# A change to a kernel

A Trainium2 kernel in raw Bass. Each change is traced through the code before it is run; then its result is given, and at the end why.

## The inputs

From the reference program:

~~~python
kernel_name = 'mk_decoder_preln_d2_seqx_r4_5f9f77'
~~~

The reference program's inputs, by name, type and shape:

~~~text
x: float32 [8, 112, 512]
ctx_2048: float32 [8, 375, 512]
mask_BxS2_ik0: int32 [8, 375]
mask_BxS2_bk0: bool [8, 375]
L0_attn_wq: float32 [512, 512]
L0_attn_bq: float32 [512]
L0_attn_wk: float32 [512, 512]
L0_attn_bk: float32 [512]
L0_attn_wv: float32 [512, 512]
L0_attn_bv: float32 [512]
L0_attn_wo: float32 [512, 512]
L0_attn_bo: float32 [512]
L0_xattn_Wq: float32 [512, 512]
L0_xattn_bq: float32 [512]
L0_xattn_Wk: float32 [512, 512]
L0_xattn_bk: float32 [512]
L0_xattn_Wv: float32 [512, 512]
L0_xattn_bv: float32 [512]
L0_xattn_Wo: float32 [512, 512]
L0_xattn_bo: float32 [512]
L0_xattn_ln_gamma: float32 [512]
L0_xattn_ln_beta: float32 [512]
L0_xattn_residual_scale: float32 []
L0_ffn_ln1_w: float32 [512]
L0_ffn_ln2_w: float32 [512]
L0_ffn_Wq: float32 [512, 4096]
L0_ffn_Wk: float32 [512, 512]
L0_ffn_Wv: float32 [512, 512]
L0_ffn_Wo: float32 [4096, 512]
L0_ffn_Wr: float32 [512, 32]
L0_ffn_expert_bias: float32 [32]
L0_ffn_Wg: float32 [32, 512, 256]
L0_ffn_Wu: float32 [32, 512, 256]
L0_ffn_Wd: float32 [32, 256, 512]
L0_ffn_Wsg: float32 [512, 256]
L0_ffn_Wsu: float32 [512, 256]
L0_ffn_Wsd: float32 [256, 512]
L1_attn_Wq: float32 [512, 512]
L1_attn_Wk: float32 [512, 512]
L1_attn_Wv: float32 [512, 512]
L1_attn_Wo: float32 [512, 512]
L1_attn_learnable_bias: float32 [32, 256]
L1_attn_softmax_offset: float32 [32]
L1_xattn_norm_w: float32 [512]
L1_xattn_wq: float32 [512, 512]
L1_xattn_wk: float32 [512, 512]
L1_xattn_wv: float32 [512, 512]
L1_xattn_wo: float32 [512, 512]
L1_xattn_wg: float32 [512, 512]
L1_ffn_w_gate: float32 [2048, 512]
L1_ffn_w_up: float32 [2048, 512]
L1_ffn_w_down: float32 [512, 2048]
~~~

## The kernel

This version passes the check below. Parts that the changes do not touch are left out, as marked.

~~~python
from collections import namedtuple
from contextlib import ExitStack, contextmanager
import numpy as np
import concourse.bass as bass
from concourse import mybir
F32 = mybir.dt.float32
F32R = mybir.dt.float32r
BF16 = mybir.dt.bfloat16
I32 = mybir.dt.int32
U8 = mybir.dt.uint8
ALU = mybir.AluOpType
ACT = mybir.ActivationFunctionType
AX_X = mybir.AxisListType.X
P = 128
B, S, D = 8, 112, 512
KC = D // P
T = B * S
NH = 2
HB = B // NH
HT = T // NH
S2 = 375
CK = 3
CW = S2 // CK
# ... lines 24 to 26 left out
E_MOE, TOPK, EI = 32, 8, 256
# ... lines 28 to 33 left out
HR = D + E_MOE
EW = 2 * KC * EI + NC * D
FFN = 2048
NG = 4
GQ = 8
# ... lines 39 to 48 left out
for _name, _w in (("count", P), ("before", S), ("steps", 2 * E_MOE), ("blocks", T // P), ("token", B), ("spare", 1)):
    MCONSTS[_name] = (_at, _w)
    _at += _w
NMCONST = _at
ROWS = {}
_at = 0
for _name, _w in (("a_bv", D), ("a_bo", D), ("x_bv", D), ("x_bo", D), ("gamma", D), ("beta", D),
                  ("ln1_w", D), ("ln2_w", D), ("norm_w", D), ("expert_bias", E_MOE),
                  ("offset", 32), ("res_scale", 1)):
# ... lines 58 to 63 stand in the diff
    def sem(n):
        taken.append(nc.alloc_semaphore(f"{name}_{n}"))
        return taken[-1]
    yield sem
    nc.clear_and_free_semaphores(taken)
    nc.all_engine_barrier()
class Early:
# ... lines 71 to 73 left out
    def add(self, src, raw, hi, lo):
        for pieces, piece in ((self.srcs, src), (self.raws, raw), (self.his, hi), (self.los, lo)):
            pieces.append(piece)
    def load(self, sp, loaded):
        for src, raw in zip(self.srcs, self.raws):
            sp.dma_start(raw, src).then_inc(loaded, 16)
    def split_high(self, act, loaded, hi_done):
        act.wait_ge(loaded, 16 * len(self.raws))
        for raw, hi in zip(self.raws, self.his):
            act.activation(hi, raw, ACT.Copy).then_inc(hi_done, 1)
    def split_low(self, pool, hi_done, lo_done):
        for n, (raw, hi, lo) in enumerate(zip(self.raws, self.his, self.los)):
            pool.wait_ge(hi_done, n + 1)
            pool.tensor_tensor(lo, raw, hi.bitcast(F32), ALU.subtract).then_inc(lo_done, 1)
def normalise(nc, g, name, src, kind, eps2=0.0, w=None, keep=None, early=None,
              first=False, ahead=()):
    with ExitStack() as ctx:
        def sb(n, shape):
            return ctx.enter_context(nc.sbuf_tensor(f"{name}_{n}", shape, F32))
        sem = ctx.enter_context(semaphores(nc, name))
# ... lines 94 to 96 left out
        stats = g.stats
# ... lines 98 to 103 left out
        stats_done, aggr_done, var_done, rstd_done, h_done = map(sem, ("stats", "aggr", "var", "rstd", "h"))
        ssq_done, ms_done, rrms_done, y_done = map(sem, ("ssq", "ms", "rrms", "y"))
        tr_done, hi_done, lo_done = map(sem, ("tr", "hi", "lo"))
        ready = h_done if kind == "ln" else y_done
        if early:
            early_in, early_hi, early_lo = map(sem, ("early_in", "early_hi", "early_lo"))
        block = ctx.enter_context(nc.Block())
        if early:
            @block.sync
            def _(sp):
                early.load(sp, early_in)
                for dst, src, arrived in ahead:
                    sp.dma_start(dst, src).then_inc(arrived, 16)
        @block.vector
        def _(dve):
            if kind != "rms":
                for b in range(B):
                    if first:
                        dve.bn_stats(stats[:, b, :], src[:, b, :]).then_inc(stats_done, 1)
                for b in range(B):
                    if first:
                        dve.wait_ge(stats_done, b + 1)
                    dve.bn_aggr(mv[:, b, :], stats[:, b, :]).then_inc(aggr_done, 1)
# ... lines 127 to 129 left out
                if kind == "ln_rms":
                    dve.tensor_tensor(ssq[:, :], rstd[:, :], rstd[:, :], ALU.mult).then_inc(ssq_done, 1)
# ... lines 132 to 189 left out
def mm3(pe, out, w_hi, w_lo, x_hi, x_lo, first, last):
    pe.matmul(out, w_hi, x_hi, start=first, stop=False)
    pe.matmul(out, w_hi, x_lo, start=False, stop=False)
    return pe.matmul(out, w_lo, x_hi, start=False, stop=last)
def project(nc, g, name, w_dram, M, out, weights, bias=None, scale=None, rope=None, value=None, also=None,
            early=None, meanwhile=None):
    with ExitStack() as ctx:
        def sb(n, shape, dt=F32):
            return ctx.enter_context(nc.sbuf_tensor(f"{name}_{n}", shape, dt))
        sem = ctx.enter_context(semaphores(nc, name))
        raw, w_hi, w_lo = weights
# ... lines 201 to 205 left out
            early_in, early_hi, early_lo = map(sem, ("early_in", "early_hi", "early_lo"))
        raw_in = [sem("raw_in0"), sem("raw_in1")]
# ... lines 208 to 210 left out
            turned = sb("turned", [P, 4, HT])
            cosd = sb("cosd", [P, 4, HT])
            swap_done, sin_done, cos_done = map(sem, ("swap", "sin", "cos"))
# ... lines 214 to 220 left out
        block = ctx.enter_context(nc.Block())
# ... lines 222 to 225 left out
        def tokens(ap):
            return ap.rearrange("p (b s) -> p b s", b=HB)
        def table(ap):
            return ap.unsqueeze(1).broadcast_to([P, HB, S])
# ... lines 230 to 255 left out
            def split_high(i, u):
                act.wait_ge(raw_in[u], 16 * i)
                act.activation(w_hi[:, u, :], raw[:, u, :], ACT.Copy).then_inc(hi_done, 1)
# ... lines 259 to 296 left out
            def split_low(i, u):
                pool.wait_ge(hi_done, 2 * i + u + 1)
                pool.tensor_tensor(w_lo[:, u, :], raw[:, u, :], w_hi[:, u, :].bitcast(F32),
                                   ALU.subtract).then_inc(lo_done, 1)
# ... lines 301 to 390 left out
def self_attention(nc, g, name, x, qT, kT, v, heads, scale, bias, wo_dram, tables_dram, wo_bias=None, sink=None, bias_in=None,
                   halves=None):
    SG = heads // 16
    N = B * SG
# ... lines 395 to 397 left out
        def sb(n, shape, dt=F32):
            return ctx.enter_context(nc.sbuf_tensor(f"{name}_{n}", shape, dt))
        sem = ctx.enter_context(semaphores(nc, name))
        wo = sb("wo", [P, KC, D])
        s_rows = sb("s_rows", [S, 2, 4, 4, NK])
        p_rows = sb("p_rows", [S, 2, 4, 4, NK])
        top = sb("top", [S, 2, 4, 4])
        pT = sb("pT", [NK, 4, 4, S])
# ... lines 406 to 413 left out
        ps_s, ps_t, ps_o, ps_y = g.bank[0:4], g.bank[4:6], g.bank[6], g.bank[7]
# ... lines 415 to 419 left out
        block = ctx.enter_context(nc.Block())
# ... lines 421 to 427 left out
        def _(sp):
            sp.dma_start(wo[:, :, :], wo_dram).then_inc(wo_in, 16)
            sp.dma_start(tables[:, :], tables_dram).then_inc(tables_in, 16)
# ... lines 431 to 450 left out
            def take_q(b):
                if b >= 2:
                    act.wait_ge(s_done, SG * (b - 1))
                for i in range(2):
                    act.activation(q_half[:, b % 2, i], qT[:, :, b * S:(b + 1) * S], ACT.Copy,
                                   scale=halves[:, i:i + 1]).then_inc(q_done, 1)
            def exponent(n, j):
                act.wait_ge(sub_done, 4 * n + j + 1)
                act.activation(p_rows[:, n % 2, j], p_rows[:, n % 2, j], ACT.Exp).then_inc(exp_done, 1)
# ... lines 460 to 509 left out
            def add(b):
                dve.wait_ge(y_done, b + 1)
                if wo_bias is not None:
                    dve.wait_ge(bo_done, b + 1)
                dve.tensor_tensor(x[:, b, :], ps_y[0:S, :], x[:, b, :], ALU.add).then_inc(add_done, 1)
# ... lines 515 to 582 left out
            def out_rows(b):
                pe.wait_ge(oT_done, b + 1)
                for k in range(KC):
                    y = pe.matmul(ps_y[0:S, :], oT[:, k, :], wo[:, k, :], start=(k == 0), stop=(k == KC - 1))
                y.then_inc(y_done, 1)
# ... lines 588 to 604 left out
def cross_attention(nc, g, name, x, qT, ctx_dram, context, w_hi, w_lo, wo_dram, kind, k_bias=None, v_bias=None,
# ... lines 606 to 609 left out
    with ExitStack() as ctx:
        def sb(n, shape, dt=F32):
            return ctx.enter_context(nc.sbuf_tensor(f"{name}_{n}", shape, dt))
        sem = ctx.enter_context(semaphores(nc, name))
# ... lines 614 to 616 left out
        kT = sb("kT", [P, 2, KC, S2P])
        v = sb("v", [CW, 2, CK, D])
        pT = sb("pT", [CW, 2, 4, CK, S])
# ... lines 620 to 627 left out
            stats = sb("stats", [S, 6])
# ... lines 629 to 635 left out
            p_rows = sb("p_rows", [S, 4, S2])
            n_top = sb("n_top", [S, H])
            den = sb("den", [S, 2, H])
            r_den = sb("r_den", [S, H])
# ... lines 640 to 643 left out
        ps_s, ps_kv, ps_o, ps_y = g.bank[0:4], g.bank[4:6], g.bank[6], g.bank[7]
        block = ctx.enter_context(nc.Block())
# ... lines 646 to 648 left out
        def _(sp):
            sp.dma_start(wo[:, :, :], wo_dram).then_inc(wo_in, 16)
            for b in range(1, B):
                if b > 1:
                    sp.wait_ge(c_lo_done, b - 1)
                sp.dma_start(c_raw[:, :, :], ctx_dram[b]).then_inc(c_in, 16)
        @block.gpsimd
        def _(pool):
            def split_low(b):
                pool.wait_ge(c_hi_done, b)
                pool.tensor_tensor(c_lo[b % 2][:, :, :], c_raw[:, :, :], c_hi[b % 2][:, :, :].bitcast(F32),
                                   ALU.subtract).then_inc(c_lo_done, 1)
# ... lines 661 to 680 left out
            def split_high(b):
                act.wait_ge(c_in, 16 * b)
                if b >= 2:
                    act.wait_ge(kv_mm, UN * (b - 1))
                act.activation(c_hi[b % 2][:, :, :], c_raw[:, :, :], ACT.Copy).then_inc(c_hi_done, 1)
# ... lines 686 to 856 left out
        def _(pe):
# ... lines 858 to 904 left out
            def turn(b, h):
                pe.wait_ge(exp_done, H * b + h + 1)
                for kc in range(CK):
                    t = pe.transpose(ps_s[h % 4][0:CW, kc * S:(kc + 1) * S], p_rows[:, h % 4, kc * CW:(kc + 1) * CW],
                                     g.const("ident")[0:S, 0:S])
                t.then_inc(t_done, 1)
            def values(b, c):
# ... lines 912 to 931 left out
                o.then_inc(pv_done, 1)
# ... lines 933 to 940 left out
            def out_rows(b):
                pe.wait_ge(oT_done, b + 1)
                for k in range(KC):
                    y = pe.matmul(ps_y[0:S, :], oT[:, k, :], wo[:, k, :], start=(k == 0), stop=(k == KC - 1))
                y.then_inc(y_done, 1)
# ... lines 946 to 960 left out
            def max_batch(b):
                for c in range(KC):
                    at = (0, 8, 12, 20)[c]
# ... lines 964 to 978 left out
                    project_part(b + 1, at + 2, at + 4)
                    if c + 1 < KC:
                        scores(b, c + 1)
                    values(b, c)
            project_part(0, 0, UN * KC)
            pe.wait_ge(wo_in, 16)
            if not clip:
                pe.wait_ge(one_set, 1)
            for b in range(B):
                if clip:
                    clip_batch(b)
                else:
                    max_batch(b)
# ... lines 992 to 1006 stand in the diff
        den = sb("den", [S, 2, 4])
# ... lines 1008 to 1164 stand in the diff
            return ctx.enter_context(nc.sbuf_tensor(f"{name}_{n}", shape, dt))
        sem = ctx.enter_context(semaphores(nc, name))
        mc = sb("consts", [P, NMCONST])
        y = sb("y", [S, B, D])
        hT = sb("hT", [P, KC, T])
        wr = sb("wr", [P, KC, E_MOE])
        shared = sb("shared", [P, EW])
# ... lines 1172 to 1175 left out
        scT = sb("scT", [E_MOE, T])
# ... lines 1177 to 1184 left out
        before = sb("before", [S, S], BF16)
# ... lines 1186 to 1190 left out
        first = sb("first", [S, E_MOE])
# ... lines 1192 to 1194 left out
        row = sb("row", [S, B, TOPK])
# ... lines 1196 to 1203 left out
        rows = sb("slot_rows", [P, 3, HR])
# ... lines 1205 to 1211 left out
        ps_gu, ps_a, ps_d, ps_t = g.bank[0:2], g.bank[2], g.bank[3:5], g.bank[5:7]
# ... lines 1213 to 1220 left out
        (consts_in, wr_in, shared_in, ring_in, rows_set, tail_set, share_set, sums_set) = map(sem, (
# ... lines 1222 to 1225 left out
        (zero_set, c16_done, aggr_done, sq_done, ms_done, rrms_done, y_done, tr_done, hT_done, x_done) = map(sem, (
            "zero", "c16", "aggr", "sq", "ms", "rrms", "y", "tr", "hT", "x"))
        (sc_done, scT_done, sct_done, sig_done, step, pos_done, nb_step, start_done, key_step, etab_mm, etab_done,
         or_done, list_done, idx_done) = map(sem, (
             "sc", "scT", "sct", "sig", "step", "pos", "nb_step", "start", "key_step", "etab_mm", "etab", "or",
             "list", "idx"))
        (gu_done, silu_done, prod_done, at_done, aT_done, dn_done, add_done) = map(sem, (
            "gu", "silu", "prod", "at", "aT", "dn", "add"))
        (bt_done, bT_done, yb_done) = map(sem, ("bt", "bT", "yb"))
        block = ctx.enter_context(nc.Block())
# ... lines 1236 to 1442 left out
            dve.tensor_copy(before[:, :], mconst("before")[0:S]).then_inc(c16_done, 1)
# ... lines 1444 to 1626 left out
        sem = ctx.enter_context(semaphores(nc, name))
# ... lines 1628 to 1630 left out
        block = ctx.enter_context(nc.Block())
# ... lines 1632 to 1634 left out
        def _(sp):
            for h in range(B // 2):
                sp.dma_start(x[:, 2 * h:2 * h + 2, :], pair(sums_dram[0], h)).then_inc(x_in[h], 16)
        @block.scalar
        def _(act):
            for h in range(B // 2):
                act.dma_start(t[:, 2 * h:2 * h + 2, :], pair(sums_dram[1], h)).then_inc(t_in[h], 16)
# ... lines 1642 to 1650 left out
def experts(nc, g, name, w_dram, E, acc, weights, shares_dram=None):
    U = NH * NC
    DT = NH * KC
    with ExitStack() as ctx:
        def sb(n, shape, dt=F32):
            return ctx.enter_context(nc.sbuf_tensor(f"{name}_{n}", shape, dt))
        sem = ctx.enter_context(semaphores(nc, name))
        raw, w_hi, w_lo = weights
# ... lines 1659 to 1665 left out
         zero) = map(sem, ("raw_in", "hi", "lo", "gu", "silu", "prod", "sh", "ah", "al", "d", "acc", "zero"))
        share_in = [sem("share_in0"), sem("share_in1")]
        block = ctx.enter_context(nc.Block())
# ... lines 1669 to 1693 left out
            def split_low(e, slot, i):
                pool.wait_ge(hi_done, NP_ * e + i + 1)
                pool.tensor_tensor(w_lo[:, slot, i * PW:(i + 1) * PW], raw[:, i * PW:(i + 1) * PW],
                                   w_hi[:, slot, i * PW:(i + 1) * PW].bitcast(F32), ALU.subtract).then_inc(lo_done, 1)
# ... lines 1698 to 1714 left out
            def split_high(e, slot, i):
                if i == 0:
                    act.wait_ge(raw_in, 16 * e)
                act.activation(w_hi[:, slot, i * PW:(i + 1) * PW], raw[:, i * PW:(i + 1) * PW], ACT.Copy).then_inc(hi_done, 1)
# ... lines 1719 to 1736 left out
            def add(e, t):
                for f in range(KC):
                    n = DT * e + KC * t + f
                    dve.wait_ge(d_done, n + 1 + D0)
                    dst = acc[:, f, t * HT:(t + 1) * HT]
                    dve.tensor_tensor(dst, ps_d[f][:, 0:HT], dst, ALU.add).then_inc(acc_done, 1)
# ... lines 1743 to 1764 left out
        def _(pe):
# ... lines 1766 to 1794 left out
            pe.sem_inc(d_done, D0)
            each_expert(pe, body)
            down(E - 1, (E - 1) % 2, 1)
def add_back(nc, g, name, x, acc, out=None):
    with semaphores(nc, name) as sem, nc.Block() as block:
        t_done, x_done, stored = map(sem, ("t", "x", "stored"))
        @block.tensor
        def _(pe):
            for b in range(B):
# ... lines 1804 to 1807 left out
                t.then_inc(t_done, 1)
        @block.vector
        def _(dve):
            for b in range(B):
                dve.wait_ge(t_done, b + 1)
                dve.tensor_tensor(x[:, b, :], g.bank[b % 4][0:S, :], x[:, b, :], ALU.add).then_inc(x_done, 1)
# ... lines 1814 to 1816 left out
        if out is not None:
            @block.sync
            def _(sp):
                for i in range(2):
                    sp.wait_ge(x_done, HB * (i + 1))
# ... lines 1822 to 1825 left out
def transposed(nc, g, name):
    with nc.sbuf_tensor(f"{name}_hT_hi", [P, KC, T], F32R) as hi, nc.sbuf_tensor(f"{name}_hT_lo", [P, KC, T], F32R) as lo:
        g.hT_hi, g.hT_lo = hi, lo
        yield
def flat(w):
    return w.rearrange("p i k n -> p (i k n)")
class Shared:
    pass
OutputNorm = namedtuple("OutputNorm", "rs bo_rs gamma beta")
def program(nc, a, out):
    with ExitStack() as ctx:
        def sb(n, shape, dt=F32):
            return ctx.enter_context(nc.sbuf_tensor(n, shape, dt))
# ... lines 1839 to 1849 stand in the diff
        y_valid = sb("y_valid", [CW, B * CK])
# ... lines 1851 to 1857 stand in the diff
        loaded = nc.alloc_semaphore("loaded")
# ... lines 1859 to 1864 stand in the diff
                sp.dma_start(x[:, :, :], a["x"].rearrange("b s d -> s b d")).then_inc(x_in, 16)
                sp.dma_start(consts[:, :], a["consts"]).then_inc(x_in, 16)
                sp.wait_ge(x_in, 32)
            @block.scalar
            def _(act):
                act.dma_start(pvec[:, :], a["pvec"]).then_inc(loaded, 16)
# ... lines 1871 to 1883 stand in the diff
                    dve.wait_ge(ready, 4)
                    dve.tensor_scalar(bo_rs[:, :], g.row("x_bo"), rs[:, 0:1], None, ALU.mult).then_inc(ready, 1)
                    dve.tensor_scalar(x_high[:, :], x_high[:, :], 50.0, None, ALU.subtract).then_inc(ready, 1)
        def weight_pair(st, name):
            return tuple(st.enter_context(nc.sbuf_tensor(f"{name}_{n}", [P, 2, KC * P], dt))
                         for n, dt in (("raw", F32), ("w_hi", F32R), ("w_lo", F32R)))
        def first_pair(w_dram, weights, reuses=False):
            return Early([w_dram[u] for u in range(2)], *([w[:, u, :] for u in range(2)] for w in weights), reuses)
        def context_parts(st, name):
            return tuple(st.enter_context(nc.sbuf_tensor(f"{name}_c_{n}", [P, KC, S2P], dt))
                         for n, dt in (("raw", F32), ("hi", F32R), ("lo", F32R)))
        def expert_weights(st, name):
            return (st.enter_context(nc.sbuf_tensor(f"{name}_raw", [P, EW], F32)),
                    st.enter_context(nc.sbuf_tensor(f"{name}_w_hi", [P, 2, EW], F32R)),
                    st.enter_context(nc.sbuf_tensor(f"{name}_w_lo", [P, 2, EW], F32R)))
        def first_expert(w_dram, weights):
            raw, w_hi, w_lo = weights
# ... lines 1901 to 1903 left out
        with ExitStack() as st:
            qk = st.enter_context(nc.sbuf_tensor("a_qk", [P, 2 * KC, T], F32))
            v = st.enter_context(nc.sbuf_tensor("a_v", [S, B, D], F32))
            with transposed(nc, g, "a"), ExitStack() as w:
                weights = weight_pair(w, "a")
# ... lines 1909 to 1912 left out
            causal = g.const("causal")[0:S].unsqueeze(1).broadcast_to([S, 4, S])
            self_attention(nc, g, "a_att", x, qk[:, 0:KC], qk[:, KC:2 * KC], v, 16, 32 ** -0.5, lambda sg, j: causal,
                           a["a_wo"], a["spread4"], wo_bias=g.row("a_bo")[0:S])
        with ExitStack() as st:
            q = st.enter_context(nc.sbuf_tensor("x_q", [P, KC, T], F32))
            kv_hi = st.enter_context(nc.sbuf_tensor("x_kv_hi", [P, 2, KC, D], F32R))
            kv_lo = st.enter_context(nc.sbuf_tensor("x_kv_lo", [P, 2, KC, D], F32R))
            context = context_parts(st, "x")
            with transposed(nc, g, "x"), ExitStack() as w:
                weights = weight_pair(w, "x")
                kv_raw = w.enter_context(nc.sbuf_tensor("x_kv_raw", [P, 2 * KC * D], F32))
                normalise(nc, g, "x_norm", x, "ln", early=first_pair(a["x_wq"], weights),
                          ahead=[(kv_raw[:, :], a["x_wkv"], x_kv_in),
                                 (context[0][:, :, :], a["ctxT"][0], x_ctx_in)])
                project(nc, g, "x_proj", a["x_wq"], KC, q, weights, bias=pvec[:, 8:12], scale=32 ** -0.5,
                        also=(a["x_wkv"], kv_raw, flat(kv_hi), flat(kv_lo), x_kv_in),
                        early=Early([a["ctxT"][0]], *([c[:, :, :]] for c in context), arrived=x_ctx_in))
            cross_attention(nc, g, "x_att", x, q, a["ctxT"], context, kv_hi, kv_lo, a["x_wo"], "clip", k_bias=pvec[:, 12:16],
# ... lines 1931 to 1936 stand in the diff
                kT = st.enter_context(nc.sbuf_tensor("f_kT", [P, NG, T], F32))
# ... lines 1938 to 1958 stand in the diff
        y_bias = ctx.enter_context(nc.sbuf_tensor("y_bias", [P, B * S2], BF16))
        with ExitStack() as st:
            qk = st.enter_context(nc.sbuf_tensor("b_qk", [P, 2 * KC, T], F32))
            v = st.enter_context(nc.sbuf_tensor("b_v", [S, B, 2 * D], F32))
            bias = st.enter_context(nc.sbuf_tensor("b_bias", [S, 32, S], F32))
            with transposed(nc, g, "b"), ExitStack() as w:
                weights = weight_pair(w, "b")
                y_mask_row = w.enter_context(nc.sbuf_tensor("y_mask_row", [P, B * S2], U8))
                def mask_to_bias(dve):
                    dve.wait_ge(y_mask_in, 16)
                    dve.tensor_scalar(y_bias[:, :], y_mask_row[:, :], 1.0, -NEG, ALU.subtract, ALU.mult)
                normalise(nc, g, "b_norm", x, "ln", early=first_pair(a["b_wqk"], weights),
# ... lines 1971 to 1977 left out
        with ExitStack() as st:
            q = st.enter_context(nc.sbuf_tensor("y_q", [P, KC, T], F32))
            gate = st.enter_context(nc.sbuf_tensor("y_gate", [S, B, D], F32))
            kv_hi = st.enter_context(nc.sbuf_tensor("y_kv_hi", [P, 2, KC, D], F32R))
            kv_lo = st.enter_context(nc.sbuf_tensor("y_kv_lo", [P, 2, KC, D], F32R))
            context = context_parts(st, "y")
            with transposed(nc, g, "y"), ExitStack() as w:
                weights = weight_pair(w, "y")
                kv_raw = w.enter_context(nc.sbuf_tensor("y_kv_raw", [P, 2 * KC * D], F32))
                normalise(nc, g, "y_norm", x, "ln_rms", eps2=1e-6, w=g.row("norm_w")[0:S], keep=gate,
                          early=first_pair(a["y_wq"], weights),
                          ahead=[(kv_raw[:, :], a["y_wkv"], y_kv_in),
                                 (context[0][:, :, :], a["ctxT"][0], y_ctx_in)])
                project(nc, g, "y_proj", a["y_wq"], KC, q, weights, scale=32 ** -0.5,
                        value=(a["y_wg"], gate, None, None, None), also=(a["y_wkv"], kv_raw, flat(kv_hi), flat(kv_lo), y_kv_in),
                        early=Early([a["ctxT"][0]], *([c[:, :, :]] for c in context), arrived=y_ctx_in))
            cross_attention(nc, g, "y_att", x, q, a["ctxT"], context, kv_hi, kv_lo, a["y_wo"], "max", mask_cols=y_valid,
                            mask_row=y_bias, gate=gate)
        with ExitStack() as st:
            acc = st.enter_context(nc.sbuf_tensor("z_acc", [P, KC, T], F32))
            with transposed(nc, g, "z"), ExitStack() as w:
                weights = expert_weights(w, "z")
# ... lines 2000 to 2029 left out
        at = np.arange(P) % half
# ... lines 2031 to 2034 left out
    for heads in (4, 8):
# ... lines 2036 to 2047 left out
    at = np.arange(P)
# ... lines 2049 to 2087 left out
    for n, keys, values in (("x_wkv", "L0_xattn_Wk", "L0_xattn_Wv"), ("y_wkv", "L1_xattn_wk", "L1_xattn_wv")):
# ... lines 2089 to 2106 left out
~~~

## The check

Each version is built for the chip and then run in the instruction-level simulator with its race detector on. The run must end, and the outputs must be finite and agree with the reference within bounds. A version can fail by a data race, a semaphore race, a deadlock, NaN or inf, wrong values, a read of memory that it has not written, or a refusal by the build. The simulator fills memory that was never written with NaN and refuses most reads of bytes that still belong to an earlier tile.

## Change 1, to the kernel above

~~~diff
--- before.py
+++ after.py
@@ -58,6 +58,7 @@
     ROWS[_name] = (_at, _w)
     _at += _w
 NROW = _at
+NROW0 = 6 * D
 @contextmanager
 def semaphores(nc, name):
     taken = []
@@ -992,15 +993,22 @@
             if not clip:
                 spread(B - 1)
             out_rows(B - 1)
-def group_attention(nc, g, name, x2, q, kT, v, grp, wo_hi, wo_lo, causal, early=None, row_stats=False):
+def group_attention(nc, g, name, x2, q, kT, v, weights, wq_dram, wo_dram, rope, causal):
+    N = NG * B
+    UG = NH * GQ
+    LEAD = 11
     W = 4 * S
+    PIECE = 2 * D
     scale = float(P) ** -0.5
     with ExitStack() as ctx:
         def sb(n, shape, dt=F32):
             return ctx.enter_context(nc.sbuf_tensor(f"{name}_{n}", shape, dt))
         sem = ctx.enter_context(semaphores(nc, name))
-        q_now = sb("q_now", [P, 2, 4, S])
-        v_now = sb("v_now", [S, P])
+        raw, w_hi, w_lo = weights
+        wo_raw = sb("wo_raw", [P, GQ * D])
+        wo_hi = sb("wo_hi", [P, GQ * D], F32R)
+        wo_lo = sb("wo_lo", [P, GQ * D], F32R)
+        turned = sb("turned", [P, 2, HT])
         p_rows = sb("p_rows", [S, 2, 4, S])
         pT = sb("pT", [S, 2, 4, S])
         top = sb("top", [S, 2, 4])
@@ -1008,157 +1016,307 @@
         r_den = sb("r_den", [S, 2, 4])
         oT_hi = sb("oT_hi", [P, 2, 4, S], F32R)
         oT_lo = sb("oT_lo", [P, 2, 4, S], F32R)
-        ps_s, ps_t, ps_o, ps_y = g.bank[0:2], g.bank[2:4], g.bank[4:6], g.bank[6:8]
-        (q_done, v_done, s_done, sr_done, top_done, sub_done, exp_done, den_done, r_done, pn_done, t_done, pT_done,
-         pv_done, oh_done, ol_done, y_done, add_done) = map(sem, (
-             "q", "v", "s", "sr", "top", "sub", "exp", "den", "r", "pn", "t", "pT", "pv", "oh", "ol", "y", "add"))
-        if early:
-            early_in, early_hi, early_lo = map(sem, ("early_in", "early_hi", "early_lo"))
+        ps_st, ps_q, ps_o, ps_y = g.bank[0:2], g.bank[2:4], g.bank[4:6], g.bank[6:8]
+        raw_in = [sem("raw_in0"), sem("raw_in1")]
+        (wh_done, wl_done, qm_done, swap_done, sin_done, cos_done, q_done) = map(sem, (
+            "wh", "wl", "qm", "swap", "sin", "cos", "q"))
+        (wo_in, wo_free, woh_done, wol_pool, wol_dve) = map(sem, ("wo_in", "wo_free", "woh", "wol_pool", "wol_dve"))
+        (s_done, sr_done, top_done, sub_done, exp_done, den_done, r_done, pn_done, t_done, pT_done, pv_done, oh_done, ol_done,
+         y_done, add_done) = map(sem, (
+             "s", "sr", "top", "sub", "exp", "den", "r", "pn", "t", "pT", "pv", "oh", "ol", "y", "add"))
         block = ctx.enter_context(nc.Block())
         def heads(ap):
             return ap[:, 0:W].rearrange("p (h s) -> p h s", h=4)
-        def each_batch(e, body):
-            body(0, True, 2)
-            with e.Fori(1, B - 2) as b:
-                body(b, False, 2)
-            body(B - 2, False, 1)
-            body(B - 1, False, 0)
-        if early:
-            @block.sync
-            def _(sp):
-                early.load(sp, early_in)
+        def tokens(ap):
+            return ap.rearrange("p (b s) -> p b s", b=HB)
+        def table(ap):
+            return ap.unsqueeze(1).broadcast_to([P, HB, S])
+        def unit_of(i):
+            return i // UG, i // GQ % NH, i % GQ
+        def unit_a(n):
+            return 2 * n + LEAD
+        def unit_b(n):
+            return 2 * n + LEAD + 1
+        def exists(i):
+            return i < NG * UG
+        def piece(p):
+            return slice(p * PIECE, (p + 1) * PIECE)
+        @block.sync
+        def _(sp):
+            def load_wo(grp):
+                if grp:
+                    sp.wait_ge(wol_pool, 2 * grp)
+                    sp.wait_ge(wol_dve, 2 * grp)
+                for p in range(4):
+                    sp.dma_start(wo_raw[:, piece(p)], wo_dram[grp, :, piece(p)]).then_inc(wo_in, 16)
+            for i in range(2, NG * UG):
+                grp, t, m = unit_of(i)
+                if i >= 4:
+                    sp.wait_ge(wl_done, i - 3)
+                sp.dma_start(raw[:, i % 2, :], wq_dram[grp, m]).then_inc(raw_in[i % 2], 16)
+                if i == 3:
+                    load_wo(0)
+                if i % UG == 2 and i > 2 and grp < NG:
+                    load_wo(grp)
         @block.gpsimd
         def _(pool):
+            def split_low(i):
+                if not exists(i):
+                    return
+                pool.wait_ge(wh_done, i - 1)
+                pool.tensor_tensor(w_lo[:, i % 2, :], raw[:, i % 2, :], w_hi[:, i % 2, :].bitcast(F32),
+                                   ALU.subtract).then_inc(wl_done, 1)
+            def sine(i):
+                if not exists(i):
+                    return
+                pool.wait_ge(swap_done, 2 * i + 2)
+                pool.tensor_tensor(tokens(turned[:, i % 2, :]), tokens(turned[:, i % 2, :]), table(rope[1]),
+                                   ALU.mult).then_inc(sin_done, 1)
+            def output_weights(grp):
+                for p in range(2):
+                    pool.wait_ge(woh_done, 4 * grp + p + 1)
+                    pool.tensor_tensor(wo_lo[:, piece(p)], wo_raw[:, piece(p)], wo_hi[:, piece(p)].bitcast(F32),
+                                       ALU.subtract).then_inc(wol_pool, 1)
             def subtract(n, u):
-                pool.wait_ge(top_done, n + 1)
+                pool.wait_ge(top_done, 2 * n + u + 1)
                 pool.tensor_tensor(p_rows[:, u], p_rows[:, u], top[:, u, :].unsqueeze(2).broadcast_to([S, 4, S]),
                                    ALU.subtract).then_inc(sub_done, 1)
             def probabilities(n, u):
-                pool.wait_ge(r_done, n + 1)
+                pool.wait_ge(r_done, 2 * n + u + 1)
                 pool.tensor_tensor(p_rows[:, u], p_rows[:, u], r_den[:, u, :].unsqueeze(2).broadcast_to([S, 4, S]),
                                    ALU.mult).then_inc(pn_done, 1)
-            def softmax(b):
-                for u in range(2):
-                    subtract(2 * b + u, u)
-                for u in range(2):
-                    probabilities(2 * b + u, u)
-            def body(b, first, left):
-                if left:
-                    softmax(b + 1)
-            softmax(0)
-            each_batch(pool, body)
-            if early:
-                early.split_low(pool, early_hi, early_lo)
+            for i in range(LEAD):
+                sine(i)
+                split_low(i + 2)
+                if i == 5:
+                    output_weights(0)
+                if i == GQ:
+                    subtract(0, 0)
+                    subtract(0, 1)
+            probabilities(0, 0)
+            probabilities(0, 1)
+            for n in range(N):
+                if n:
+                    sine(unit_b(n - 1))
+                    split_low(unit_b(n - 1) + 2)
+                sine(unit_a(n))
+                if n + 1 < N:
+                    for u in range(2):
+                        subtract(n + 1, u)
+                    for u in range(2):
+                        probabilities(n + 1, u)
+                split_low(unit_a(n) + 2)
+                if n and n % B == 0:
+                    output_weights(n // B)
         @block.scalar
         def _(act):
-            def take_q(b):
+            def split_high(i):
+                if not exists(i):
+                    return
+                act.wait_ge(raw_in[i % 2], 16 * (i // 2))
+                act.wait_ge(qm_done, i - 1)
+                act.activation(w_hi[:, i % 2, :], raw[:, i % 2, :], ACT.Copy).then_inc(wh_done, 1)
+            def swap(i):
+                if not exists(i):
+                    return
+                act.wait_ge(qm_done, i + 1)
+                if i >= 2:
+                    act.wait_ge(q_done, i - 1)
+                act.activation(turned[0:64, i % 2, :], ps_q[i % 2][64:P, 0:HT], ACT.Copy).then_inc(swap_done, 1)
+                act.activation(turned[64:P, i % 2, :], ps_q[i % 2][0:64, 0:HT], ACT.Copy).then_inc(swap_done, 1)
+            def output_weights(grp):
+                for p in range(4):
+                    act.wait_ge(wo_in, 16 * (4 * grp + 4))
+                    if grp and p < 3:
+                        act.wait_ge(wo_free, 3 * grp - 2 + p)
+                    elif grp:
+                        act.wait_ge(y_done, B * grp)
+                    act.activation(wo_hi[:, piece(p)], wo_raw[:, piece(p)], ACT.Copy).then_inc(woh_done, 1)
+            def exponent(n, u):
+                act.wait_ge(sub_done, 2 * n + u + 1)
+                act.activation(p_rows[:, u], p_rows[:, u], ACT.Exp).then_inc(exp_done, 1)
+            def turned_rows(n, u):
+                act.wait_ge(t_done, 2 * n + u + 1)
+                if n:
+                    act.wait_ge(pv_done, 2 * n - 1 + u)
+                act.activation(pT[:, u], heads(ps_st[u][0:S]), ACT.Copy).then_inc(pT_done, 1)
+            def heads_high(n, u):
+                act.wait_ge(pv_done, 2 * n + u + 1)
+                if n:
+                    act.wait_ge(y_done, n)
+                act.activation(oT_hi[:, u], heads(ps_o[u]), ACT.Copy).then_inc(oh_done, 1)
+            for i in range(LEAD):
+                swap(i)
+                split_high(i + 2)
+                if i == 4:
+                    output_weights(0)
+                if i == GQ + 1:
+                    exponent(0, 0)
+                    exponent(0, 1)
+            for n in range(N):
                 for u in range(2):
-                    act.activation(q_now[:, u], q[:, 4 * u:4 * u + 4, bass.ds(b * S, S)], ACT.Copy).then_inc(q_done, 1)
-            def take_v(b):
-                act.activation(v_now[:, :], v[:, bass.ds(b, 1), grp * P:(grp + 1) * P].squeeze(1), ACT.Copy
-                               ).then_inc(v_done, 1)
-            def exponents(b):
+                    turned_rows(n, u)
+                if n:
+                    swap(unit_b(n - 1))
+                    split_high(unit_b(n - 1) + 2)
+                swap(unit_a(n))
+                split_high(unit_a(n) + 2)
+                if n + 1 < N:
+                    for u in range(2):
+                        exponent(n + 1, u)
+                if n and n % B == 0:
+                    output_weights(n // B)
                 for u in range(2):
-                    act.wait_ge(sub_done, 2 * b + u + 1)
-                    act.activation(p_rows[:, u], p_rows[:, u], ACT.Exp).then_inc(exp_done, 1)
-            def body(b, first, left):
-                for u in range(2):
-                    act.wait_ge(t_done, 2 * b + u + 1)
-                    act.activation(pT[:, u], heads(ps_t[u][0:S]), ACT.Copy).then_inc(pT_done, 1)
-                if left:
-                    exponents(b + 1)
-                if left == 2:
-                    act.wait_ge(s_done, 2 * b + 4)
-                    take_q(b + 2)
-                for u in range(2):
-                    act.wait_ge(pv_done, 2 * b + u + 1)
-                    act.activation(oT_hi[:, u], heads(ps_o[u]), ACT.Copy).then_inc(oh_done, 1)
-                if left:
-                    take_v(b + 1)
-            take_q(0)
-            take_v(0)
-            exponents(0)
-            act.wait_ge(s_done, 2)
-            take_q(1)
-            each_batch(act, body)
-            if early:
-                early.split_high(act, early_in, early_hi)
+                    heads_high(n, u)
         @block.vector
         def _(dve):
-            def scale_mask_max(b):
+            def cosine(i):
+                if not exists(i):
+                    return
+                dve.wait_ge(swap_done, 2 * i + 2)
+                grp, t, m = unit_of(i)
+                if grp:
+                    dve.wait_ge(s_done, 2 * (B * (grp - 1) + HB * (t + 1)))
+                dve.tensor_tensor(tokens(q[:, m, t * HT:(t + 1) * HT]), tokens(ps_q[i % 2][:, 0:HT]), table(rope[0]),
+                                  ALU.mult).then_inc(cos_done, 1)
+            def put_q(i):
+                if not exists(i):
+                    return
+                grp, t, m = unit_of(i)
+                now = q[:, m, t * HT:(t + 1) * HT]
+                dve.wait_ge(sin_done, i + 1)
+                dve.wait_ge(cos_done, i + 1)
+                dve.tensor_tensor(now, now, turned[:, i % 2, :], ALU.add).then_inc(q_done, 1)
+            def output_weights(grp):
+                for p in range(2, 4):
+                    dve.wait_ge(woh_done, 4 * grp + p + 1)
+                    dve.tensor_tensor(wo_lo[:, piece(p)], wo_raw[:, piece(p)], wo_hi[:, piece(p)].bitcast(F32),
+                                      ALU.subtract).then_inc(wol_dve, 1)
+            def scale_mask_max(n, u):
+                dve.wait_ge(s_done, 2 * n + u + 1)
+                if n:
+                    dve.wait_ge(t_done, 2 * n - 1 + u)
+                dve.scalar_tensor_tensor(p_rows[:, u], heads(ps_st[u][0:S]), scale, causal, ALU.mult,
+                                         ALU.add).then_inc(sr_done, 1)
+                dve.wait_ge(sr_done, 2 * n + u + 1)
+                dve.tensor_reduce(top[:, u, :], p_rows[:, u], AX_X, ALU.max).then_inc(top_done, 1)
+            def denominator(n, u):
+                dve.wait_ge(exp_done, 2 * n + u + 1)
+                dve.tensor_reduce(den[:, u, :], p_rows[:, u], AX_X, ALU.add).then_inc(den_done, 1)
+                dve.wait_ge(den_done, 2 * n + u + 1)
+                dve.reciprocal(r_den[:, u, :], den[:, u, :]).then_inc(r_done, 1)
+            def add(n):
+                b = n % B
+                dve.wait_ge(y_done, n + 1)
+                if n >= B:
+                    dve.wait_ge(add_done, n - B + 1)
+                dve.tensor_tensor(x2[:, b, :], ps_y[n % 2][0:S, :], x2[:, b, :], ALU.add).then_inc(add_done, 1)
+                if n >= N - B:
+                    dve.wait_ge(add_done, n + 1)
+                    dve.bn_stats(g.stats[:, b, :], x2[:, b, :])
+            def heads_low(n, u):
+                dve.wait_ge(oh_done, 2 * n + u + 1)
+                dve.tensor_tensor(oT_lo[:, u], heads(ps_o[u]), oT_hi[:, u].bitcast(F32),
+                                  ALU.subtract).then_inc(ol_done, 1)
+            for i in range(LEAD):
+                cosine(i)
+                put_q(i)
+                if i == 6:
+                    output_weights(0)
+                if i == GQ:
+                    scale_mask_max(0, 0)
+                    scale_mask_max(0, 1)
+            denominator(0, 0)
+            denominator(0, 1)
+            for n in range(N):
+                if n:
+                    cosine(unit_b(n - 1))
+                    put_q(unit_b(n - 1))
+                cosine(unit_a(n))
+                if n + 1 < N:
+                    for u in range(2):
+                        scale_mask_max(n + 1, u)
+                put_q(unit_a(n))
+                if n + 1 < N:
+                    for u in range(2):
+                        denominator(n + 1, u)
+                if n:
+                    add(n - 1)
+                if n and n % B == 0:
+                    output_weights(n // B)
                 for u in range(2):
-                    dve.wait_ge(s_done, 2 * b + u + 1)
-                    dve.scalar_tensor_tensor(p_rows[:, u], heads(ps_s[u][0:S]), scale, causal, ALU.mult,
-                                             ALU.add).then_inc(sr_done, 1)
-                    dve.wait_ge(sr_done, 2 * b + u + 1)
-                    dve.tensor_reduce(top[:, u, :], p_rows[:, u], AX_X, ALU.max).then_inc(top_done, 1)
-            def denominator(n, u):
-                dve.wait_ge(exp_done, n + 1)
-                dve.tensor_reduce(den[:, u, :], p_rows[:, u], AX_X, ALU.add).then_inc(den_done, 1)
-                dve.wait_ge(den_done, n + 1)
-                dve.reciprocal(r_den[:, u, :], den[:, u, :]).then_inc(r_done, 1)
-            def add(n, b, u):
-                dve.wait_ge(y_done, n + 1)
-                dve.wait_ge(add_done, n + 2)
-                dve.tensor_tensor(x2[:, bass.ds(b, 1), :], ps_y[u][0:S, :].unsqueeze(1), x2[:, bass.ds(b, 1), :],
-                                  ALU.add).then_inc(add_done, 1)
-                if row_stats and u == 1:
-                    dve.wait_ge(add_done, n + 3)
-                    dve.bn_stats(g.stats[:, bass.ds(b, 1), :].squeeze(1), x2[:, bass.ds(b, 1), :].squeeze(1))
-            def body(b, first, left):
-                if left:
-                    scale_mask_max(b + 1)
-                for u in range(2):
-                    if not first:
-                        add(2 * b - 2 + u, b - 1, u)
-                    if left:
-                        denominator(2 * b + 2 + u, u)
-                for u in range(2):
-                    dve.wait_ge(oh_done, 2 * b + u + 1)
-                    dve.tensor_tensor(oT_lo[:, u], heads(ps_o[u]), oT_hi[:, u].bitcast(F32),
-                                      ALU.subtract).then_inc(ol_done, 1)
-            dve.sem_inc(add_done, 2)
-            scale_mask_max(0)
-            for u in range(2):
-                denominator(u, u)
-            each_batch(dve, body)
-            for u in range(2):
-                add(2 * B - 2 + u, B - 1, u)
+                    heads_low(n, u)
+            add(N - 1)
         @block.tensor
         def _(pe):
-            def scores(b):
+            def query(i):
+                if not exists(i):
+                    return
+                grp, t, m = unit_of(i)
+                if i >= 2:
+                    pe.wait_ge(wl_done, i - 1)
+                    pe.wait_ge(cos_done, i - 1)
+                for k in range(KC):
+                    at = slice(k * P, (k + 1) * P)
+                    now = slice(t * HT, (t + 1) * HT)
+                    o = mm3(pe, ps_q[i % 2][:, 0:HT], w_hi[:, i % 2, at], w_lo[:, i % 2, at],
+                            g.hT_hi[:, k, now], g.hT_lo[:, k, now], k == 0, k == KC - 1)
+                o.then_inc(qm_done, 1)
+            def scores(n):
+                grp, b = divmod(n, B)
+                now = slice(b * S, (b + 1) * S)
+                pe.wait_ge(q_done, UG * grp + (GQ if b < HB else UG))
                 for u in range(2):
-                    pe.wait_ge(q_done, 2 * b + u + 1)
+                    if n:
+                        pe.wait_ge(pT_done, 2 * n - 1 + u)
                     for j in range(4):
-                        s = pe.matmul(ps_s[u][0:S, j * S:(j + 1) * S], q_now[:, u, j, :], kT[:, grp, bass.ds(b * S, S)],
+                        s = pe.matmul(ps_st[u][0:S, j * S:(j + 1) * S], q[:, 4 * u + j, now], kT[:, grp, now],
                                       start=True, stop=True)
                     s.then_inc(s_done, 1)
-            def out_rows(b):
+            def turn(n, u):
+                pe.wait_ge(pn_done, 2 * n + u + 1)
+                for j in range(4):
+                    t = pe.transpose(ps_st[u][0:S, j * S:(j + 1) * S], p_rows[:, u, j, :], g.const("ident")[0:S, 0:S])
+                t.then_inc(t_done, 1)
+            def values(n):
+                grp, b = divmod(n, B)
                 for u in range(2):
-                    pe.wait_ge(ol_done, 2 * b + u + 1)
-                    pe.wait_ge(add_done, 2 * b + u + 1)
-                    for j in range(4):
-                        at = slice((4 * u + j) * D, (4 * u + j + 1) * D)
-                        y = mm3(pe, ps_y[u][0:S, :], oT_hi[:, u, j, :], oT_lo[:, u, j, :], wo_hi[:, at], wo_lo[:, at],
-                                j == 0, j == 3)
-                    y.then_inc(y_done, 1)
-            def body(b, first, left):
+                    pe.wait_ge(pT_done, 2 * n + u + 1)
+                    if n:
+                        pe.wait_ge(ol_done, 2 * n - 1 + u)
+                    pe.matmul(ps_o[u][:, 0:W], v[:, b, grp * P:(grp + 1) * P], pT[:, u], start=True, stop=True
+                              ).then_inc(pv_done, 1)
+            def out_rows(n):
+                grp, b = divmod(n, B)
+                if n >= 2:
+                    pe.wait_ge(add_done, n - 1)
+                for h in range(GQ):
+                    if h % 4 == 0:
+                        pe.wait_ge(ol_done, 2 * n + h // 4 + 1)
+                    if b == 0 and h % 2 == 0:
+                        pe.wait_ge(wol_pool if h < 4 else wol_dve, 2 * grp + h // 2 % 2 + 1)
+                    at = slice(h * D, (h + 1) * D)
+                    y = mm3(pe, ps_y[n % 2][0:S, :], oT_hi[:, h // 4, h % 4, :], oT_lo[:, h // 4, h % 4, :],
+                            wo_hi[:, at], wo_lo[:, at], h == 0, h == GQ - 1)
+                    if b == B - 1 and h % 2 and h < GQ - 1:
+                        y.then_inc(wo_free, 1)
+                y.then_inc(y_done, 1)
+            for i in range(GQ + 1):
+                query(i)
+            scores(0)
+            for i in range(GQ + 1, LEAD):
+                query(i)
+            for n in range(N):
                 for u in range(2):
-                    pe.wait_ge(pn_done, 2 * b + u + 1)
-                    for j in range(4):
-                        t = pe.transpose(ps_t[u][0:S, j * S:(j + 1) * S], p_rows[:, u, j, :], g.const("ident")[0:S, 0:S])
-                    t.then_inc(t_done, 1)
-                if left:
-                    scores(b + 1)
-                if not first:
-                    out_rows(b - 1)
-                pe.wait_ge(v_done, b + 1)
-                for u in range(2):
-                    pe.wait_ge(pT_done, 2 * b + u + 1)
-                    pe.matmul(ps_o[u][:, 0:W], v_now[:, :], pT[:, u], start=True, stop=True).then_inc(pv_done, 1)
-            scores(0)
-            each_batch(pe, body)
-            out_rows(B - 1)
+                    turn(n, u)
+                query(unit_a(n))
+                if n + 1 < N:
+                    scores(n + 1)
+                if n:
+                    out_rows(n - 1)
+                values(n)
+                query(unit_b(n))
+            out_rows(N - 1)
 def moe(nc, g, name, x, x2, w, wr_dram, bias, consts_dram, w_dram, rows_dram, sums_dram):
     with ExitStack() as ctx:
         def sb(n, shape, dt=F32):
@@ -1839,11 +1997,14 @@
         g = Shared()
         g.bank = [ctx.enter_context(nc.psum_tensor(f"bank{i}", [P, 512], F32)) for i in range(8)]
         consts = sb("consts", [P, NCONST])
-        rows = sb("slot_rows", [P, NROW])
+        rows = sb("late_rows", [P, NROW - NROW0])
         pvec = sb("pvec", [P, 16])
         x = sb("x", [S, B, D])
         g.const = lambda n: consts[:, CONSTS[n][0]:CONSTS[n][0] + CONSTS[n][1]]
-        g.row = lambda n: rows[:, ROWS[n][0]:ROWS[n][0] + ROWS[n][1]]
+        def row(n):
+            at, width = ROWS[n]
+            return rows0[:, at:at + width] if at < NROW0 else rows[:, at - NROW0:at - NROW0 + width]
+        g.row = row
         x_mask = sb("x_mask", [CW, B * CK], I32)
         x_high = sb("x_high", [CW, B * CK])
         y_mask = sb("y_mask", [CW, B * CK], U8)
@@ -1851,7 +2012,6 @@
         g.ones = sb("ones", [P, 32])
         g.stats = sb("stats", [S, B, 6])
         rs = sb("rs", [P, 1])
-        bo_rs = sb("bo_rs", [P, D])
         m_rows = nc.dram_tensor("m_rows", (TROWS, HR), F32).ap()
         m_sums = [nc.dram_tensor(f"m_sum{i}", (TROWS, D), F32).ap() for i in range(2)]
         x_in = nc.alloc_semaphore("x_in")
@@ -1859,6 +2019,9 @@
         ready = nc.alloc_semaphore("ready")
         x_kv_in, x_ctx_in, y_kv_in, y_ctx_in, b_bias_in, y_mask_in = (
             nc.alloc_semaphore(n) for n in ("x_kv_in", "x_ctx_in", "y_kv_in", "y_ctx_in", "b_bias_in", "y_mask_in"))
+        first_two = ctx.enter_context(ExitStack())
+        rows0 = first_two.enter_context(nc.sbuf_tensor("early_rows", [P, NROW0], F32))
+        bo_rs = first_two.enter_context(nc.sbuf_tensor("bo_rs", [P, D], F32))
         with nc.Block() as block:
             @block.sync
             def _(sp):
@@ -1871,13 +2034,14 @@
                 act.dma_start(x_mask[:, :], a["x_mask"]).then_inc(loaded, 16)
                 act.dma_start(y_mask[:, :], a["y_mask"]).then_inc(loaded, 16)
                 act.wait_ge(x_in, 32)
-                act.dma_start(rows[:, :], a["rows"].partition_broadcast(P)).then_inc(loaded, 16)
+                act.dma_start(rows0[:, :], a["rows"][0:NROW0].partition_broadcast(P)).then_inc(loaded, 16)
+                act.dma_start(rows[:, :], a["rows"][NROW0:NROW].partition_broadcast(P)).then_inc(loaded, 16)
         def small_parts():
             with nc.Block() as block:
                 @block.vector
                 def _(dve):
                     dve.memset(g.ones[:, :], 1.0).then_inc(ready, 1)
-                    dve.wait_ge(loaded, 16 * 4)
+                    dve.wait_ge(loaded, 16 * 5)
                     dve.tensor_scalar(x_high[:, :], x_mask[:, :], 0.5, 100.0, ALU.is_gt, ALU.mult).then_inc(ready, 1)
                     dve.tensor_copy(y_valid[:, :], y_mask[:, :]).then_inc(ready, 1)
                     dve.tensor_scalar(rs[:, :], g.row("res_scale"), 0.0, 0.3, ALU.max, ALU.min).then_inc(ready, 1)
@@ -1931,6 +2095,7 @@
                             v_bias=g.row("x_bv")[0:CW], mask_cols=x_high,
                             norm=OutputNorm(rs=rs[0:S, 0:1], bo_rs=bo_rs[0:S, :], gamma=g.row("gamma")[0:S],
                                             beta=g.row("beta")[0:S]))
+        first_two.close()
         with nc.sbuf_tensor("f_x2", [S, B, D], F32) as x2:
             with ExitStack() as st:
                 v = st.enter_context(nc.sbuf_tensor("f_v", [S, B, D], F32))
@@ -1938,21 +2103,13 @@
                 weights = weight_pair(st, "f")
                 causal = g.const("causal")[0:S].unsqueeze(1).broadcast_to([S, 4, S])
                 rope = (g.const("cos128"), g.const("sin128"), 0)
-                with transposed(nc, g, "f"), ExitStack() as inner:
+                with transposed(nc, g, "f"):
                     normalise(nc, g, "f_norm", x, "ln_rms", eps2=1e-5, w=g.row("ln1_w")[0:S], keep=x2,
                               early=first_pair(a["f_wk"], weights))
                     project(nc, g, "f_k", a["f_wk"], NG, kT, weights, rope=rope, value=(a["f_wv"], v, NG, P, None),
                             early=first_pair(a["f_wq"][0], weights, reuses=True))
-                    q = inner.enter_context(nc.sbuf_tensor("f_q", [P, GQ, T], F32))
-                    wo_hi = inner.enter_context(nc.sbuf_tensor("f_wo_hi", [P, GQ * D], F32R))
-                    wo_lo = inner.enter_context(nc.sbuf_tensor("f_wo_lo", [P, GQ * D], F32R))
-                    for grp in range(NG):
-                        with nc.sbuf_tensor(f"f_wo_raw{grp}", [P, 2 * D], F32) as wo_raw:
-                            project(nc, g, f"f_q{grp}_proj", a["f_wq"][grp], GQ, q, weights, rope=rope,
-                                    also=(a["f_wo"][grp], wo_raw, wo_hi, wo_lo, None))
-                        group_attention(nc, g, f"f_att{grp}", x2, q, kT, v, grp, wo_hi, wo_lo, causal,
-                                        first_pair(a["f_wq"][grp + 1], weights) if grp + 1 < NG else None,
-                                        row_stats=grp + 1 == NG)
+                    with nc.sbuf_tensor("f_q", [P, GQ, T], F32) as q:
+                        group_attention(nc, g, "f_att", x2, q, kT, v, weights, a["f_wq"], a["f_wo"], rope, causal)
             moe(nc, g, "m", x, x2, g.row("ln2_w")[0:S], a["m_wr"], g.row("expert_bias")[0:S], a["m_consts"],
                 a["m_w"], m_rows, m_sums)
         sum_back(nc, g, "m_add", x, m_sums)
~~~

### Trace

1. Hunks in order.
   - `NROW0 = 6 * D` = 3072 is added.
   - `group_attention` is rewritten. One block now covers all four groups (N=32 batches, 64 query units). It has new `wo_raw/wo_hi/wo_lo`, `turned`, `ps_st`=banks 0-1, `ps_q`=2-3, `ps_o`=4-5, `ps_y`=6-7, and new semaphores.
   - `rows` shrinks to NROW-NROW0 columns and `g.row` dispatches by offset.
   - `bo_rs` and the new `rows0` move into `first_two`, closed after the x layer.
   - The row load becomes two DMAs, and the wait becomes `16 * 5`.
   - The call site drops the per-group `project` and allocates only `f_q` around one call.

2. Row split. The widths before `ln1_w` are six times 512, so `gamma` and `beta` end at 3072 and `ln1_w` starts at 3072. `rows[:, at - NROW0:...]` gives it column 0. No row straddles the cut. DMAs on `loaded` are pvec, x_mask, y_mask, rows0 and rows: five, total 80, matching `dve.wait_ge(loaded, 16 * 5)`. After `first_two.close()` the printed uses are ln1_w, ln2_w, expert_bias and norm_w, all in `rows`. `bo_rs` is last used in the x layer's `OutputNorm`. Every tensor entered after `first_two` is in a closed `with`, so the release is nested.

3. Raw weights. Units 0 and 1 come from the early pair of `f_k`. The first load is i=2 on `raw_in[0]`, giving 16, and `split_high(2)` waits 16*(2//2)=16. For i=4 the count is 32, and the load waits `wl_done` 1, which is `split_low(2)`. In general `split_low(i)` makes `wl_done` i-1, so `wait_ge(wl_done, i - 3)` means unit i-2 was fully read. Could two DMAs in flight meet one wait on `raw_in`? No: load i is issued only after load i-2 was consumed. The last is i=63: target 16*31=496, after 31 loads of odd units 3..63.

4. `w_hi/w_lo`. `split_high(i)` waits `qm_done` i-1, which is query(i-2) complete. `split_low(i)` follows through `wh_done` i-1. `query(i)` waits `wl_done` i-1. Call orders: prologue splits 2..12, n=0 gives 13, n=1 gives 14 and 15. Queries are 0..10, 11, 12, then 13. All are monotonic, so the counts mean what they say.

5. `ps_q` and `turned`. query(i) waits `cos_done` i-1, so cosine(i-2) has read the bank, and cosine itself waits `swap_done` 2i+2, both ACT reads. ACT and VectorE therefore never share the bank at once, and TensorE comes after both. `turned` slot: swap(i) waits `q_done` i-1, so put_q(i-2) is finished. `put_q` waits `sin_done` and `cos_done` i+1, which covers the same-engine read after write.

6. `q` reuse between groups. Unit 16 (group 1, t=0) waits `s_done` 2*(0+4)=8, scores 0..3. Unit 24 (t=1) waits 16, scores 0..7. Does that block VectorE? cosine(16)=unit_b(2) is issued at n=3, and scores(3) is issued by TensorE at n=2. cosine(24)=unit_b(6) is at n=7, with scores(7) at n=6. Forward: scores(8) waits `q_done` 24, where unit 23=unit_a(6) is put at n=6 and scores(8) is issued at n=7. scores(12) waits 32, where unit 31=unit_a(10) precedes n=11. No cycle.

7. Prologue. TensorE runs queries 0..8, then scores(0) waiting `q_done` 8. VectorE at i=8 does cosine(8), put_q(8), then the maxima. GpSimd at i=8 does sine(8), split_low(10), then subtract. split_low(10) needs split_high(10), which needs `qm_done` 9 = query(8). query(9) needs split_low(9), issued at i=7. ACT exponent is at i=9 after swap(9). Closed.

8. Steady trip n. TensorE: turn(n), query(2n+11), scores(n+1), out_rows(n-1), values(n), query(2n+12). query(2n+11) needs split_low(2n+11) and cosine(2n+9), both from trip n-1. ACT's swap(2n+11) needs that query, before any exponent. VectorE's cosine(2n+11) then releases the maxima, whose scores need `pT_done` of n and the `q_done` counts of step 6. query(2n+12) needs split_low(2n+12), early in GpSimd's trip. `exists` turns units ≥64 off in every engine alike. No cycle.

9. Softmax buffers. scores(n+1,u) waits `pT_done` 2n+1+u, so ACT left `ps_st[u]`. The maximum for n+1 waits `t_done` 2n+1+u before overwriting `p_rows`, and that chain (pn, r, exp, sub) also frees `top`, `r_den` and `den`. turn(n,u) waits `pn_done`, later than VectorE's read of the bank. `pT` waits `pv_done` 2n-1+u, values(n-1,u). All close.

10. Heads and output. `values` waits `ol_done` 2n-1+u = heads_low(n-1,u), after heads_high, so `ps_o` readers are serial. heads_high waits `y_done` n, freeing `oT_hi` and, through `oh_done`, `oT_lo`. out_rows(n) waits `add_done` n-1 = add(n-2), so `ps_y[n%2]` is free. One accumulation runs h=0 to 7 in one 512-column bank with one start and no other group in that bank. x2: add(n) waits `add_done` n-B+1. Statistics at n=24..31 wait for their own add and fill all eight b.

11. Output weights. Four DMAs share `wo_in`, but ACT waits for the full 64*(grp+1), and the next group's loads wait `wol_pool` and `wol_dve` 2*grp. The Trainium skill warns that a partial count proves nothing when DMAs share a semaphore; only full totals are used. Loads fire at i=3, 18, 34 and 50. Does the SP wait at i=34 (wol 4, produced at n=8) stall? Unit 34 is issued after split_low(32), n=10, so no. Overwriting: group 1, piece 0 waits `wo_free` 1 (h=1 of out_rows(7)), pieces 1 and 2 wait 2 and 3, piece 3 waits `y_done` 8. TensorE issues out_rows(7) in trip 8, needing only `ol_done` 16 and `add_done` 6, so ACT's wait before heads_high(8) resolves. out_rows(8) waits pool 3,4 and dve 3,4, the right pieces.

12. Operands. fp32r pairs are written by ACT Copy and a GpSimd or VectorE subtraction into F32R tensors. GpSimd touches only SBUF. VectorE instructions take at most one PSUM tensor (`ps_q` with table, `ps_st` with causal, `ps_o` with oT_hi, `ps_y` with x2). Widths are 448 or 512 fp32, within a bank. The layout of `a["f_wo"]` is in lines left out; the former 2*D-wide `wo_raw` is consistent with [grp, P, GQ*D], but does not prove it.

13. Space, bytes per partition.
   - Late rows 6404, x 16384, small tensors about 700: 23488.
   - x2 16384, v 16384, kT 14336, weights 12288, hT 28672, q 28672: 140224.
   - wo 49152, turned 3584, p_rows and pT 7168, sums 96, oT 7168: 207392.
   - The Trainium skill gives about 208 KiB, leaving about 5,400 bytes, or about 1,350 columns, for `consts`. NCONST is left out; the named ident, causal, cos128 and sin128 take 464 columns (1856 bytes), total 209248. The 14336 bytes moved into `first_two` are what makes room. This fits unless more than about 900 further columns or padding exist.

14. Weighing. No counted wait is short, no cycle appears, and no bank has two engines unordered. The riskiest new access is the overwrite of `wo_hi` while TensorE finishes the previous group, closed by `act.wait_ge(wo_free, 3 * grp - 2 + p)` and `y_done, B * grp`. The residual risk is the unseen NCONST, then the unseen weight layout. The forecast is a pass.

Verdict before the run: it passes the check (chance of passing: 87 in 100).

### Result

The version passed the check. It also gave the right result on a Trainium2 chip.

## Why change 1 passed

A near version failed with a data race:

~~~text
PsumBankConflict: PSUM bank conflict (core 0): Activation READ(bank2) and the earlier DVE READ(bank2) both use PSUM bank 2, partitions 64-95, and nothing orders them: the earlier instruction is DVE instruction #510 and engine Activation is only synchronized with DVE instructions through #509.
Prior Instruction I-7761 : DVE TensorTensor wait:S[f_att_qm]>=1 out=[dt.float32@f_q_set:[[7168, 128], [1, 448]]] in=[dt.float32@bank2_set:[[512, 128], [1, 448]], dt.float32@consts_set+466:[[698, 128], [0, 4], [1, 112]]] op=AluOpType.mult  update:S[f_att_cos]++1
[cut]
~~~

From that version to this one:

~~~diff
--- before.py
+++ after.py
@@ -1174,5 +1174,5 @@
                 if not exists(i):
                     return
-                dve.wait_ge(qm_done, i + 1)
+                dve.wait_ge(swap_done, 2 * i + 2)
                 grp, t, m = unit_of(i)
                 if grp:
@@ -1256,5 +1256,4 @@
                 if i >= 2:
                     pe.wait_ge(wl_done, i - 1)
-                    pe.wait_ge(swap_done, 2 * i - 2)
                     pe.wait_ge(cos_done, i - 1)
                 for k in range(KC):
~~~

The most fragile place is the query bank `ps_q[i % 2]`, which has two readers. ScalarE copies its halves into `turned` in `swap`, and VectorE multiplies the whole tile in `cosine`. `dve.wait_ge(swap_done, 2 * i + 2)` holds `cosine(i)` until both ScalarE copies of unit i are complete. `query(i)` then waits `cos_done` i-1, so TensorE rewrites the bank only after `cosine(i-2)`, and through it after both of that unit's swaps.

The near version let VectorE start on `dve.wait_ge(qm_done, i + 1)`, the same event that releases ScalarE. Its message names I-7761, a VectorE multiply of bank 2 with `wait:S[f_att_qm]>=1`, against an Activation read of bank 2 at partitions 64-95. That read is likely the copy from `ps_q[0][64:P]` in `swap(0)`. The direct `swap_done` wait it had in `query` ordered only the later matmul and never the two readers. With `cosine` after the swaps, that wait is implied by `cos_done` and could go.

The deciding rule is on the PSUM skill page and in the message: two engines may not access one bank and 32-partition quadrant at once, reads included.

The trace in hindsight. The forecast was right. Step 5 decided it: `cosine` waits `swap_done` 2i+2, so "ACT and VectorE never share the bank at once", and TensorE follows both. The recounts hold: query order in 4, `s_done` 8 and 16 in 6, wo loads at i=3, 18, 34, 50 in 11, and 207392 bytes before `consts` in 13.

Steps 12 and 13 rested on left-out lines. The pass settles the weight layout and the space. The message prints a `consts` row of 698 columns, 2792 bytes, which brings the sum to 210184 and leaves about 2,600 of about 212,800. Step 14 ranked the `wo_hi` overwrite as riskiest; the near run shows that the paired reads of `ps_q` were the place that broke.

To carry over. When ScalarE and VectorE both read one PSUM bank after the same matmul, check that one reader waits for the other's completion, not only for the matmul. A later TensorE wait on both does not order them.
